# A change to a kernel

A Trainium2 kernel in raw Bass. Each change is traced through the code before it is run; then its result is given, and at the end why.

## The inputs

From the reference program:

~~~python
kernel_name = 'mk_audio_tower_d1_tok_audfeat768_r4_4eade9'
~~~

The reference program's inputs, by name, type and shape:

~~~text
x: float32 [128, 125, 192]
L0_tok_gamma: float32 [192]
L0_tok_beta: float32 [192]
L0_tok_w: float32 [192]
L0_tok_b: float32 [1]
L0_attn_w_qkv: float32 [192, 2304]
L0_attn_w_out: float32 [768, 192]
L0_attn_b_out: float32 [192]
L0_ffn_shared_gate: float32 [192, 384]
L0_ffn_shared_up: float32 [192, 384]
L0_ffn_shared_down: float32 [384, 192]
L0_ffn_routed_gate: float32 [3, 192, 384]
L0_ffn_routed_up: float32 [3, 192, 384]
L0_ffn_routed_down: float32 [3, 384, 192]
L0_ffn_router_w: float32 [192, 3]
L0_ffn_routing_bias: float32 [3]
~~~

## The kernel

This version passes the check below. Parts that the changes do not touch are left out, as marked.

~~~python
from contextlib import ExitStack
import concourse.bass as bass
from concourse import mybir
ALU = mybir.AluOpType
ACT = mybir.ActivationFunctionType
F32 = mybir.dt.float32
F32R = mybir.dt.float32r
F16 = mybir.dt.float16
I16 = mybir.dt.int16
U32 = mybir.dt.uint32
AX_X = mybir.AxisListType.X
LN_EPS = 1e-5
HEADS = 12
DH = 64
TOPK = 2
class Group:
    def __init__(self, reg, off=0):
        self.reg, self.off = reg, off
# ... lines 19 to 25 left out
def wait(eng, sem, g, per, k):
    v = g.count(per, k)
    if not isinstance(v, int) or v > 0:
        eng.wait_ge(sem, v)
def wait_apart(eng, sem, g, per, k, passed):
    wait(eng, sem, g, per, k)
    eng.sem_inc(passed, 1)
def audio_tower_kernel(nc, x, gamma, beta, tok_w, tok_b, w_qkv, w_out, b_out, sh_gate, sh_up, sh_down,
                       rt_gate, rt_up, rt_down, router_w, routing_bias, out):
    B, N, D = x.shape
    KEEP = int(N * 0.7)
    GB = 4
    NG = B // GB
    TOK = GB * KEEP
    NT = 3
    TT = TOK // NT
    D1 = 128
    D2 = D - D1
    INNER = HEADS * DH
    E = rt_gate.shape[0]
    NE = E + 1
    I = sh_gate.shape[1]
    IC = I // 128
# ... lines 49 to 59 stand in the diff
    PIECE = 768
    NPQ = 3 * INNER // PIECE
    NPW = WC // PIECE
    PIECES = [2, 0, 1] + list(range(NPQ, NPW))
    SCALE = DH ** -0.5
    assert TOK % NT == 0 and TOK <= 512 and NE * IC == UNITS and 2 * I == PIECE and E == 3 and TOPK == 2
    PAIRS = [(b, t) for b in range(GB) for t in range(NT)
             if b * KEEP < (t + 1) * TT and (b + 1) * KEEP > t * TT]
    NP = len(PAIRS)
    with ExitStack() as ctx:
        def sb(name, shape, dt=F32):
            return ctx.enter_context(nc.sbuf_tensor(name, shape, dt))
        def sem(name):
            return ctx.enter_context(nc.semaphore(name))
# ... lines 74 to 78 left out
        ident = sb("ident", [128, 128])
# ... lines 80 to 99 left out
        mask = sb("mask", [N, NP, TT], F16)
        h = sb("h", [TT, NT, D])
        hb = sb("hb", [TT, NT, D])
        h2 = sb("h2", [TT, NT, D])
        acc = sb("acc", [TT, NT, D])
        xn = sb("xn", [TT, NT, D])
        xs = sb("xs", [TT, NT, 3 * 128], F32R)
        lst = sb("lst", [TT, NT, 6])
        lmv = sb("lmv", [TT, NT, 2])
        lrs = sb("lrs", [TT, NT])
        xT = sb("xT", [128, 3, TOK], F32R)
# ... lines 111 to 127 stand in the diff
            "p (r a n) -> p r a n", r=2, a=2)
        spare = hT[:, :, :].rearrange("p c n -> p (c n)")[:, 4 * PIECE:4 * PIECE + 2 * D]
        wrow, brow = spare[:, 0:D], spare[:, D:2 * D]
        z = sb("z", [TT, NT, E])
        rjunk = sb("rjunk", [TT, E, D])
# ... lines 133 to 138 left out
        cw = sb("cw", [TT, NT, E])
        ps = ctx.enter_context(nc.psum_tensor("ps", [128, 8, 512], F32))
        GU0 = 4
# ... lines 142 to 152 stand in the diff
        S = {n: sem("s_" + n) for n in names}
        def bank(k, parts, cols):
# ... lines 155 to 160 stand in the diff
            wait(eng, S["prj_d"], g, len(DVE_OUT), d)
# ... lines 162 to 167 stand in the diff
            def bcast(dst, src, done):
                sp.dma_start(dst, src.partition_broadcast(128)).then_inc(S[done], 16)
            def load_x(g):
                v = g.index()
                src = x[v * GB:v * GB + GB] if isinstance(v, int) else x[bass.ds(v * GB, GB), :, :]
                sp.dma_start(xt[:, :, :], src.rearrange("b n d -> n b d")).then_inc(S["ld_x"], 16)
            def load_piece(k):
                if k >= 2:
                    if k - 2 < NPQ:
                        sp.wait_ge(S["w_los_d"], k - 1)
                    else:
                        sp.wait_ge(S["w_los_p"], k - 1 - NPQ)
                if k < NPQ:
                    c = PIECES[k]
                    parts = [(w_qkv[:, PIECE * c:PIECE * (c + 1)], 0, PIECE)]
                else:
                    e = k - NPQ
                    gt, up = (sh_gate, sh_up) if e == 0 else (rt_gate[e - 1], rt_up[e - 1])
                    parts = [(gt, 0, I), (up, I, 2 * I)]
                for w, a, b in parts:
                    sp.dma_start(stage[:, k % 2, 0, a:b], w[0:D1, :]).then_inc(S[f"ld_w{k % 2}"], 16)
                    sp.dma_start(stage[0:D2, k % 2, 1, a:b], w[D1:D, :]).then_inc(S[f"ld_w{k % 2}"], 16)
                    sp.dma_start(stage[D2:2 * D2, k % 2, 1, a:b], w[D1:D, :]).then_inc(S[f"ld_w{k % 2}"], 16)
            def store(g):
                wait_apart(sp, S["comb"], g, CS, CS, S["passed_s"])
                v = g.index()
                flat = out.rearrange("b k d -> (b k) d")
# ... lines 195 to 206 stand in the diff
            bcast(wrow, tok_w, "ld_const")
            bcast(brow, beta, "ld_const")
            sp.dma_start(score0[:, 1:2], tok_b.partition_broadcast(128)).then_inc(S["ld_const"], 16)
# ... lines 210 to 213 left out
            sp.dma_start(rjunk[:, :, :].rearrange("q e d -> q (e d)"),
                         router_w.rearrange("d e -> (d e)").partition_broadcast(TT)).then_inc(S["ld_bias"], 16)
            for k in range(2, NPQ):
                load_piece(k)
            sp.dma_start(w_o[:, :, :], w_out.rearrange("(c p) d -> p c d", p=128)).then_inc(S["ld_small"], 16)
            sp.dma_start(w_down[:, 0, :, :], sh_down.rearrange("(c p) d -> p c d", p=128)).then_inc(S["ld_small"], 16)
# ... lines 220 to 222 left out
            sp.wait_ge(S["f_dot"], GB)
# ... lines 224 to 228 left out
            def step(g, ffn, nxt, nxt2):
                if nxt2:
                    wait_apart(sp, S["f_dot"], g + 1, GB, GB, S["passed_s"])
# ... lines 232 to 234 left out
                if nxt:
# ... lines 236 to 238 left out
            with sp.Fori(2, NG - 2) as i:
# ... lines 240 to 243 left out
            sp.wait_ge(S["st_out"], 16 * NG)
        @block.tensor
        def _(pe):
# ... lines 247 to 253 stand in the diff
                last.then_inc(S["f_bc"], 1)
            def select(g):
                wait(pe, S["f_mask"], g, GB, GB)
                for t in range(NT):
                    mine = [n for n, (b, u) in enumerate(PAIRS) if u == t]
                    for n in mine:
                        last = mm(ps[0:TT, 3, 4 * t:4 * t + 1], mask[:, n, :], token[:, PAIRS[n][0]:PAIRS[n][0] + 1],
                                  start=(n == mine[0]), stop=(n == mine[-1]))
                last.then_inc(S["f_sel"], 1)
            def to_features(banks, done):
                for k in range(3):
                    for t in range(NT):
                        last = mm(ps[:, banks[k], t * TT:(t + 1) * TT], xs[:, t, 128 * k:128 * (k + 1)].bitcast(F32),
                                  ident[0:TT, 0:TT], start=True, stop=True, is_transpose=True)
                    last.then_inc(done, 1)
# ... lines 269 to 279 stand in the diff
                for n in range(NPR):
                    bk = GU0 + n % 4
                    if n < 4:
                        wait(pe, S["comb"], g + -2, CS, CS)
                    else:
                        m = n - 4
                        if m in DVE_OUT:
# ... lines 287 to 298 stand in the diff
                        dst = bank(bk, TT, VH)
                    for k, (hl, wc, xk) in enumerate(TERMS):
                        w = half[hl]
                        if n >= NV:
                            last = mm(dst, w[:, wc, 128 * c:128 * (c + 1)], xT[:, xk, :], start=(k == 0), stop=(k == 4))
                        else:
                            c0 = 2 * INNER + VH * f
                            last = mm(dst, xT[:, xk, TT * t:TT * (t + 1)], w[:, wc, c0:c0 + VH],
                                      start=(k == 0), stop=(k == 4))
                    last.then_inc(S["prj"], 1)
                    if n == 5 and rows is not None:
                        rank_rows(rows)
# ... lines 311 to 329 stand in the diff
                    last = mm(ps[0:KEEP, 2, k * KEEP:(k + 1) * KEEP], p[:, u % 2, k, :], ident[0:KEEP, 0:KEEP],
                              start=True, stop=True, is_transpose=True)
                last.then_inc(S["t_pe"], 1)
            def weigh_v(g, u, ranked=False):
                wait(pe, S["pte"], g, UNITS, u + 1)
                if u == 0:
# ... lines 336 to 345 stand in the diff
                if c == 0:
                    wait(pe, S["yev_a"], g, 2, 2)
                    wait(pe, S["yev_d"], g, 1, 1)
                    if g.reg is None and g.off == 0:
                        pe.wait_ge(S["w_his"], NPW)
                        pe.wait_ge(S["w_los_p"], NPW - NPQ)
                if c == 0 and projected:
                    copied(pe, g + 1, NPR - 1)
                if c == 0 and not projected:
                    wait(pe, S["comb"], g, CS, 0)
                if c >= 2:
                    wait(pe, S["hts"], g, HC, c - 1)
                e, ic = divmod(c, IC)
                for up in range(2):
                    dst = bank(GU0 + 2 * (c % 2) + up, 128, TOK)
                    c0 = 3 * INNER + e * 2 * I + up * I + 128 * ic
                    for k, (hl, wc, xk) in enumerate(TERMS):
# ... lines 363 to 373 stand in the diff
                    for c in range(IC):
                        ex = 2 * pair + e
# ... lines 376 to 400 stand in the diff
                        last.then_inc(S["wo_pe"], 1)
# ... lines 402 to 407 stand in the diff
                    if attn and s < UNITS:
                        scores(g, s)
                    if nxt and s == 0:
                        select(g + 1)
                    if ffn and s >= 1:
# ... lines 413 to 415 left out
                    if attn and s >= 2:
                        weigh_v(g, s - 2, nxt)
                if ffn:
                    down(g + -1, 0)
                if attn:
# ... lines 421 to 433 stand in the diff
                    project(g + 1, g + 2 if nxt2 else None, g)
                elif attn:
                    experts_to_features(g)
# ... lines 437 to 450 left out
        def _(act):
            af = nc.scalar.activation
            def split_weights(k):
# ... lines 454 to 456 left out
                af(w_hi[:, :, PIECE * c:PIECE * (c + 1)], stage[:, k % 2, :, :], ACT.Copy).then_inc(S["w_his"], 1)
            def high_part_tokens(g):
                wait(act, S["x_norm"], g, 1, 1)
                wait(act, S["yt_pe"], g + -1, 3, 0)
                af(xs[:, :, 0:D], xn[:, :, :], ACT.Copy).then_inc(S["x_hi"], 1)
            def high_part_experts(g, nxt):
                wait(act, S["y_norm"], g, 1, 1)
                if nxt:
                    wait(act, S["xt_pe"], g + 1, 3, 3)
                af(xs[:, :, 0:D], xn[:, :, :], ACT.Copy).then_inc(S["y_hi"], 1)
            def centre(g):
                wait(act, S["f_negmu"], g, 1, 1)
                wait(act, S["f_dot"], g, GB, 0)
                for b in range(GB):
                    af(xc[:, b, :], xt[:, b, :], ACT.Identity, bias=neg_mean[:, b:b + 1]).then_inc(S["f_xc"], 1)
            def features(dst, k, bk, src, g, done):
                wait(act, src, g, 3, k + 1)
                af(dst[:, k, :], bank(bk, 128, TOK), ACT.Copy).then_inc(done, 1)
# ... lines 475 to 489 stand in the diff
                    wait(act, S["pv_pe"], g, UNITS, u - 1)
                af(pT[:, u % 2, :, :], bank(2, KEEP, HU * KEEP).rearrange("q (a n) -> q a n", a=HU),
                   ACT.Copy).then_inc(S["pte"], 1)
            def tanh_gate(g, c):
                wait(act, S["gate_pe"], g, HC, c + 1)
                if c >= 2:
# ... lines 496 to 503 stand in the diff
            def step(g, ffn, nxt, nxt2, attn=True):
                for s in range(UNITS + 1):
                    if ffn and s >= 1:
                        tanh_gate(g + -1, s - 1)
                    if attn and s < UNITS:
# ... lines 509 to 526 stand in the diff
                    for n in ACT_OUT[0:5]:
                        projected(g + 1, n)
                if attn:
                    high_part_experts(g, nxt)
                if nxt:
                    for n in ACT_OUT[5:11]:
                        projected(g + 1, n)
                if attn:
                    features(yT, 0, 2, S["yt_pe"], g, S["yev_a"])
                    features(yT, 2, 1, S["yt_pe"], g, S["yev_a"])
                if nxt:
# ... lines 538 to 542 left out
            split_weights(0)
            centre(first)
            for k in range(1, NPQ):
# ... lines 546 to 553 stand in the diff
            step(first + 1, True, True, True)
            with act.Fori(2, NG - 2) as i:
                step(Group(i), True, True, True)
# ... lines 557 to 560 left out
        def _(dve):
            v = nc.vector
            def split_low(k):
                dve.wait_ge(S["w_his"], k + 1)
                c = PIECES[k]
                v.tensor_tensor(w_lo[:, :, PIECE * c:PIECE * (c + 1)], stage[:, k % 2, :, :],
                                w_hi[:, :, PIECE * c:PIECE * (c + 1)].bitcast(F32), ALU.subtract).then_inc(S["w_los_d"], 1)
# ... lines 568 to 588 left out
            def rank(g, b):
# ... lines 590 to 593 left out
                v.tensor_scalar(junk[:, 0, :], row, s, None, ALU.is_gt, ALU.add,
                                accum_out=rk[:, 0, b:b + 1]).then_inc(S["f_rank"], 1)
# ... lines 596 to 598 left out
            def masks(g):
# ... lines 600 to 607 left out
                for b in range(GB):
                    mine = [n for n, (c, t) in enumerate(PAIRS) if c == b]
# ... lines 610 to 612 left out
            def kept_numbers(g):
                wait(dve, S["f_sel"], g, 1, 1)
                wait(dve, S["f_row"], g, 1, 1)
                wait(dve, S["ld_h"], g, 16 * NT, 0)
                v.tensor_tensor(idx[:, :], ps[0:TT, 3, 0:4 * NT].rearrange("q (t c) -> q t c", c=4)[:, :, 0], row0[:, :],
                                ALU.add).then_inc(S["f_idx"], 1)
                wait(dve, S["f_idx"], g, 1, 1)
                v.tensor_scalar(row0[:, :], row0[:, :], float(GB * N), None, ALU.add).then_inc(S["f_row"], 1)
            def ln_stats(src, g, k):
                for t in range(NT):
                    v.bn_stats(lst[:, t, :], src[:, t, :]).then_inc(S[k + "_bn"], 1)
                wait_apart(dve, S[k + "_bn"], g, NT, NT, S["passed_d"])
                for t in range(NT):
                    v.bn_aggr(lmv[:, t, :], lst[:, t, :]).then_inc(S[k + "_aggr"], 1)
            def normalise(src, g, k, other, split):
                wait(dve, S[k + "_rstd"], g, 1, 1)
                wait(dve, S[other + "_hi"], split, 1, 1)
                wait(dve, S[other + "_lo"], split, 1, 1)
                for t in range(NT):
                    last = v.tensor_scalar(xn[:, t, :], src[:, t, :], lmv[:, t, 0:1], lrs[:, t:t + 1],
                                           ALU.subtract, ALU.mult)
                last.then_inc(S[k + "_norm"], 1)
            def features(dst, bk, src, g, done):
                wait(dve, src, g, 3, 2)
                v.tensor_copy(dst[:, 1, :], bank(bk, 128, TOK)).then_inc(done, 1)
# ... lines 638 to 672 stand in the diff
                v.scalar_tensor_tensor(out=t, in0=t, scalar=1.0, in1=bank(GU0 + 2 * (c % 2), 128, TOK), op0=ALU.add,
                                       op1=ALU.mult).then_inc(S["silus"], 1)
            def hidden(g, c):
                wait(dve, S["silus"], g, HC, c + 1)
                wait(dve, S["up_pe"], g, HC, c + 1)
                v.scalar_tensor_tensor(out=hT[:, c, :], in0=th[:, c % 2, :], scalar=0.5,
# ... lines 679 to 688 stand in the diff
                wait(dve, S["dn_pe"], g, 2 * NT, n + 1)
# ... lines 690 to 715 stand in the diff
                    wait(dve, S["y_norm"], g, 1, 1)
                for e in range(E):
                    n = t * E + e
                    wait(dve, S["rdot"], g, E * NT, n - E + 1)
                    v.tensor_tensor_reduce(out=rjunk[:, e, :], in0=xn[:, t, :], in1=w_router[0:TT, e, :], scale=1.0,
                                           scalar=0.0, op0=ALU.mult, op1=ALU.add,
                                           accum_out=z[:, t, e:e + 1]).then_inc(S["rdot"], 1)
            def router_logits(g):
                wait(dve, S["rdot"], g, E * NT, E * NT)
                v.tensor_tensor(z[:, :, :], z[:, :, :], bias_r[0:TT, :].unsqueeze(1).to_broadcast([TT, NT, E]),
                                ALU.add).then_inc(S["rz"], 1)
            def router_probs(g):
                wait(dve, S["rexp"], g, 1, 1)
                v.tensor_scalar(ez[:, :, :], ez[:, :, :], 1.0, None, ALU.add).then_inc(S["rone"], 1)
                wait(dve, S["rone"], g, 1, 1)
                v.reciprocal(pr[:, :, :], ez[:, :, :]).then_inc(S["rprob"], 1)
            def router_share(g):
                wait(dve, S["rkeep"], g, 4, 4)
                v.reciprocal(rden[:, :], den[:, :, 1]).then_inc(S["rden_s"], 1)
            def step(g, ffn, nxt, nxt2, attn=True):
                for s in range(UNITS + 1):
                    if attn and s == 1 and (g.reg is not None or g.off > 0):
                        router_probs(g + -1)
                    if attn and s == 4 and (g.reg is not None or g.off > 0):
                        router_share(g + -1)
# ... lines 741 to 800 stand in the diff
                if nxt:
                    projected(g + 1, 3)
                if attn:
                    normalise(h2, g, "y", "x", g + 1 if nxt else g)
                    router_dots(g, 0)
                    router_dots(g, 1)
                if nxt:
# ... lines 808 to 831 left out
            v.tensor_tensor(score0[:, 0:1], score0[:, 0:1], score0[:, 1:2], ALU.add).then_inc(S["c_s0"], 1)
# ... lines 833 to 841 left out
            split_low(0)
            score_dots(first)
            split_low(1)
            dve.wait_ge(S["c_mask"], 2 + NP + 1)
# ... lines 846 to 848 left out
            v.memset(row0[:, :], 0.0).then_inc(S["f_row"], 1)
            kept_numbers(first)
            for k in range(2, NPQ):
                split_low(k)
            dve.wait_ge(S["ld_h"], 16 * NT)
# ... lines 854 to 860 stand in the diff
                if n == 11:
                    for b in range(GB):
                        rank(first + 1, b)
# ... lines 864 to 872 left out
        def _(pool):
            q = nc.gpsimd
            q.memset(ident[:, :], 0.0).then_inc(S["c_ident"], 1)
# ... lines 876 to 890 left out
            def score_rstd(g):
                wait(pool, S["f_aggr"], g, GB, GB)
                wait(pool, S["f_scale"], g, 1, 0)
                q.tensor_tensor(rstd[:, :], mv[:, :, 1], eps[0:N, 0:GB], ALU.add).then_inc(S["f_eps"], 1)
                wait(pool, S["f_eps"], g, 1, 1)
                q.tensor_tensor(rstd[:, :], rstd[:, :], neg_half[0:N, 0:GB], ALU.pow).then_inc(S["f_rstd"], 1)
            def ln_rstd(g, k):
                wait(pool, S[k + "_aggr"], g, NT, NT)
                q.tensor_tensor(lrs[:, :], lmv[:, :, 1], eps[0:TT, 0:NT], ALU.add).then_inc(S[k + "_eps"], 1)
                wait(pool, S[k + "_eps"], g, 1, 1)
                q.tensor_tensor(lrs[:, :], lrs[:, :], neg_half[0:TT, 0:NT], ALU.pow).then_inc(S[k + "_rstd"], 1)
            def low_part(g, k):
                wait(pool, S[k + "_hi"], g, 1, 1)
                q.tensor_tensor(xs[:, :, D:D + D2], xn[:, :, D1:D], xs[:, :, D1:D].bitcast(F32), ALU.subtract)
                q.tensor_tensor(xs[:, :, 2 * 128:3 * 128], xn[:, :, 0:D1], xs[:, :, 0:D1].bitcast(F32),
                                ALU.subtract).then_inc(S[k + "_lo"], 1)
            def gather(g):
                wait(pool, S["f_idx"], g, 1, 1)
                wait(pool, S["hbs"], g, 1, 0)
                wait_apart(pool, S["x_norm"], g, 1, 0, S["passed_p"])
# ... lines 911 to 919 stand in the diff
                q.tensor_tensor(hb[:, :, :], h[:, :, :], bias_o[0:TT, :].unsqueeze(1).to_broadcast([TT, NT, D]),
                                ALU.add).then_inc(S["hbs"], 1)
            def router_pick(g):
                wait(pool, S["rprob"], g, 1, 1)
                wait(pool, S["comb"], g, CS, 0)
                p0, p1, p2 = (pr[:, :, e] for e in range(E))
                q.tensor_tensor(cmp[:, :, 0], p0, p1, ALU.subtract)
                q.tensor_tensor(cmp[:, :, 1], p0, p2, ALU.subtract)
                q.tensor_tensor(cmp[:, :, 2], p1, p2, ALU.subtract).then_inc(S["rcmp"], 1)
                wait_apart(pool, S["rcmp"], g, 4, 1, S["passed_p"])
                q.tensor_scalar(cmp[:, :, 0:3], cmp[:, :, 0:3], 0.0, None, ALU.is_ge).then_inc(S["rcmp"], 1)
                wait_apart(pool, S["rcmp"], g, 4, 2, S["passed_p"])
                q.tensor_scalar(cmp[:, :, 3:6], cmp[:, :, 0:3], -1.0, 1.0, ALU.mult, ALU.add).then_inc(S["rcmp"], 1)
# ... lines 933 to 935 left out
                q.tensor_tensor(keep[:, :, 2], cmp[:, :, 1], cmp[:, :, 2], ALU.mult).then_inc(S["rcmp"], 1)
                wait_apart(pool, S["rcmp"], g, 4, 4, S["passed_p"])
                q.tensor_scalar(keep[:, :, :], keep[:, :, :], -1.0, 1.0, ALU.mult, ALU.add).then_inc(S["rkeep"], 1)
                wait(pool, S["rkeep"], g, 4, 1)
                q.tensor_tensor(keep[:, :, :], keep[:, :, :], pr[:, :, :], ALU.mult).then_inc(S["rkeep"], 1)
                wait(pool, S["rkeep"], g, 4, 2)
                q.tensor_tensor(den[:, :, 0], keep[:, :, 0], keep[:, :, 1], ALU.add).then_inc(S["rkeep"], 1)
                wait(pool, S["rkeep"], g, 4, 3)
                q.tensor_tensor(den[:, :, 1], den[:, :, 0], keep[:, :, 2], ALU.add).then_inc(S["rkeep"], 1)
                wait(pool, S["rden_s"], g, 1, 1)
                q.tensor_tensor(cw[:, :, :], keep[:, :, :], rden[:, :].unsqueeze(2).to_broadcast([TT, NT, E]),
                                ALU.mult).then_inc(S["cws"], 1)
            def split_low(k):
                pool.wait_ge(S["w_his"], k + 1)
                c = PIECES[k]
                q.tensor_tensor(w_lo[:, :, PIECE * c:PIECE * (c + 1)], stage[:, k % 2, :, :],
                                w_hi[:, :, PIECE * c:PIECE * (c + 1)].bitcast(F32), ALU.subtract).then_inc(S["w_los_p"], 1)
            def step(g, ffn, nxt, nxt2, attn=True):
                if nxt:
                    gather(g + 1)
                if ffn:
                    router_pick(g + -1)
                else:
                    for k in range(NPQ, NPW):
                        split_low(k)
# ... lines 961 to 967 stand in the diff
                    ln_rstd(g, "y")
                if nxt:
                    residual_bias(g + 1)
                if attn:
                    low_part(g, "y")
            first = Group(None)
# ... lines 974 to 980 stand in the diff
            residual_bias(first)
            step(first, False, True, True)
# ... lines 983 to 1009 left out
~~~

## The check

Each version is built for the chip and then run in the instruction-level simulator with its race detector on. The run must end, and the outputs must be finite and agree with the reference within bounds. A version can fail by a data race, a semaphore race, a deadlock, NaN or inf, wrong values, a read of memory that it has not written, or a refusal by the build. The simulator fills memory that was never written with NaN and refuses most reads of bytes that still belong to an earlier tile.

## Change 1, to the kernel above

~~~diff
--- before.py
+++ after.py
@@ -49,11 +49,9 @@
     HC = NE * IC
     QK = 2 * INNER // 128
     OC = INNER // 128
-    HU = 4
-    UNITS = GB * HEADS // HU
-    PH = HEADS // 2
+    HU = GB
+    UNITS = HEADS
     VH = INNER // 2
-    VW = DH + 1
     NV = 2 * NT
     NPR = NV + QK
     WC = 3 * INNER + NE * 2 * I
@@ -111,17 +109,14 @@
         yT = sb("yT", [128, 3, TOK], F32R)
         qk = sb("qk", [128, QK, TOK])
         oT = qk[:, 0:OC, :]
-        v1 = sb("v1", [KEEP, GB, HEADS, VW])
-        def pairs_of(u):
-            return [divmod(HU * (u // 2) + i, PH) for i in range(HU)]
+        v1 = sb("v1", [KEEP, GB, INNER])
+        vt = sb("vt", [TT, NT, INNER])
         p = sb("p", [KEEP, 2, HU, KEEP])
         pT = sb("pT", [KEEP, 2, HU, KEEP])
         mx = sb("mx", [KEEP, 2, HU])
+        nmx = sb("nmx", [KEEP, 2, HU])
+        psum = sb("psum", [KEEP, 2, HU])
         rsum = sb("rsum", [KEEP, 2, HU])
-        o_v = sb("o_v", [128, GB * PH * 2 * DH])
-        o = o_v[0:KEEP, :].rearrange("q (n d) -> q n d", d=2 * DH)
-        vt = o_v[0:TT, 0:NT * HEADS * VW].rearrange("q (t n) -> q t n", t=NT)
-        vth = o_v[0:TT, 0:NT * HEADS * VW].rearrange("q (t a d) -> q t a d", t=NT, a=HEADS)
         hT = sb("hT", [128, HC, TOK])
         th = sb("th", [128, 2, TOK])
         stage = hT[:, :, :].rearrange("p c n -> p (c n)")[:, 0:4 * PIECE].rearrange(
@@ -142,11 +137,11 @@
         names = """ld_const ld_bias ld_w0 ld_w1 ld_x st_out ld_small
             c_ident c_mask c_ones c_neg c_gw c_bw c_s0 c_rw w_his w_los_d w_los_p
             f_bn f_aggr f_negmu f_eps f_rstd f_xc f_dot f_scale f_score f_bc f_rank f_rk f_mask
-            f_sel f_row f_idx ld_h ld_v v_ones hbs
+            f_sel f_row f_idx ld_h ld_v hbs
             x_bn x_aggr x_eps x_rstd x_norm x_hi x_lo
             y_bn y_aggr y_eps y_rstd y_norm y_hi y_lo
             xt_pe xev_a xev_d prj prj_a prj_d
-            s_pe smax ssub sexp t_pe pte pv_pe orec onm ot_pe oev_a oev_d wo_pe h2s
+            s_pe smax snmx sexp srec pnm t_pe pte pv_pe oev_a oev_d wo_pe h2s
             yt_pe yev_a yev_d gate_pe up_pe tanhs silus hts dn_pe comb
             passed_d passed_p passed_s
             rdot rz rexp rone rprob rcmp rkeep rden_s cws""".split()
@@ -155,6 +150,9 @@
             return ps[0:parts, k, 0:cols]
         DVE_OUT = [n for n in range(NPR) if n % 4 == 3]
         ACT_OUT = [n for n in range(NPR) if n % 4 != 3]
+        def qk_chunk(n):
+            c, k = divmod(n - NV, 2)
+            return OC * k + c
         def copied(eng, g, n):
             d, a = sum(m <= n for m in DVE_OUT), sum(m <= n for m in ACT_OUT)
             wait(eng, S["prj_a"], g, len(ACT_OUT), a)
@@ -162,6 +160,8 @@
         TERMS = [("lo", 0, 0), ("hi", 0, 2), ("lo", 1, 1), ("hi", 1, 1), ("hi", 0, 0)]
         half = {"hi": w_hi, "lo": w_lo}
         CS = 4 * NT
+        def tile_and_pair(n):
+            return [(0, 0), (1, 0), (0, 1), (1, 1), (2, 0), (2, 1)][n]
         block = ctx.enter_context(nc.Block())
         @block.sync
         def _(sp):
@@ -195,12 +195,11 @@
                 dst = flat[v * TOK:(v + 1) * TOK] if isinstance(v, int) else flat[bass.ds(v * TOK, TOK), :]
                 sp.dma_start(dst.rearrange("(t q) d -> q t d", t=NT), acc[:, :, :]).then_inc(S["st_out"], 16)
             def align_v(g):
-                wait_apart(sp, S["v_ones"], g, 1, 1, S["passed_s"])
                 wait_apart(sp, S["prj_a"], g, len(ACT_OUT), sum(n < NV for n in ACT_OUT), S["passed_s"])
                 wait_apart(sp, S["prj_d"], g, len(DVE_OUT), sum(n < NV for n in DVE_OUT), S["passed_s"])
                 for b, t in PAIRS:
                     lo, hi = max(b * KEEP, t * TT), min((b + 1) * KEEP, (t + 1) * TT)
-                    sp.dma_start(v1[lo - b * KEEP:hi - b * KEEP, b, :, :].rearrange("q a d -> q (a d)"),
+                    sp.dma_start(v1[lo - b * KEEP:hi - b * KEEP, b, :],
                                  vt[lo - t * TT:hi - t * TT, t, :]).then_inc(S["ld_v"], 16)
             load_x(Group(None))
             bcast(gw[:, :], gamma, "ld_const")
@@ -247,7 +246,7 @@
             mm = nc.tensor.matmul
             def rank_rows(g):
                 wait(pe, S["f_score"], g, 1, 1)
-                wait(pe, S["xev_d"], g + -1, 1, 1)
+                wait(pe, S["h2s"], g + -2, 2, 2)
                 for b in range(GB):
                     last = mm(ps[0:N, 3, b * N:(b + 1) * N], score[:, 2, b:b + 1].to_broadcast([N, N]),
                               ident[0:N, 0:N], start=True, stop=True, is_transpose=True)
@@ -269,11 +268,9 @@
             def tokens_to_features(g):
                 wait(pe, S["x_hi"], g, 1, 1)
                 wait(pe, S["x_lo"], g, 1, 1)
+                wait(pe, S["sexp"], g, HU * UNITS, 0)
                 wait(pe, S["pte"], g, UNITS, 0)
-                wait(pe, S["onm"], g, UNITS, 0)
-                wait(pe, S["oev_a"], g, OC // 2, 0)
-                wait(pe, S["f_idx"], g, 1, 1)
-                to_features((2, 3, 0), S["xt_pe"])
+                to_features((0, 1, 2), S["xt_pe"])
             def project(g, rows, experts):
                 wait(pe, S["xev_a"], g, 2, 2)
                 wait(pe, S["xev_d"], g, 1, 1)
@@ -287,12 +284,12 @@
                             wait(pe, S["prj_d"], g, len(DVE_OUT), DVE_OUT.index(m) + 1)
                         else:
                             wait(pe, S["prj_a"], g, len(ACT_OUT), ACT_OUT.index(m) + 1)
-                    if g.reg is None and g.off == 0 and (n == 0 or n >= NV and (n - NV) % (PIECE // 128) == 0):
-                        k = 1 if n == 0 else 2 + (n - NV) // (PIECE // 128)
+                    if g.reg is None and g.off == 0 and n in (0, NV, NV + 1):
+                        k = 1 if n == 0 else 2 + n - NV
                         pe.wait_ge(S["w_his"], k)
                         pe.wait_ge(S["w_los_d"], k)
                     if n >= NV:
-                        c = n - NV
+                        c = qk_chunk(n)
                         dst = bank(bk, 128, TOK)
                     else:
                         t, f = divmod(n, 2)
@@ -311,19 +308,20 @@
                     if n == 13 and experts is not None:
                         experts_to_features(experts)
             def scores(g, u):
+                c, r = u // 2, DH * (u % 2)
+                if u % 2 == 0:
+                    copied(pe, g, NV + 2 * c + 1)
                 if u == 0:
-                    copied(pe, g, NPR - 1)
                     wait(pe, S["yev_d"], g + -1, 1, 1)
                     wait(pe, S["yev_a"], g + -1, 2, 2)
                 if u >= 2:
-                    wait(pe, S["ssub"], g, UNITS, u - 1)
-                r = DH * (u % 2)
-                for i, (b, c) in enumerate(pairs_of(u)):
-                    last = mm(ps[0:KEEP, u % 2, i * KEEP:(i + 1) * KEEP], qk[r:r + DH, c, KEEP * b:KEEP * (b + 1)],
-                              qk[r:r + DH, QK // 2 + c, KEEP * b:KEEP * (b + 1)], start=True, stop=True)
+                    wait(pe, S["sexp"], g, HU * UNITS, HU * (u - 1))
+                for b in range(GB):
+                    last = mm(ps[0:KEEP, u % 2, b * KEEP:(b + 1) * KEEP], qk[r:r + DH, c, KEEP * b:KEEP * (b + 1)],
+                              qk[r:r + DH, OC + c, KEEP * b:KEEP * (b + 1)], start=True, stop=True)
                 last.then_inc(S["s_pe"], 1)
             def transpose_p(g, u):
-                wait(pe, S["sexp"], g, UNITS, u + 1)
+                wait(pe, S["pnm"], g, UNITS, u + 1)
                 if u > 0:
                     wait(pe, S["pte"], g, UNITS, u)
                 for k in range(HU):
@@ -336,10 +334,11 @@
                     wait(pe, S["ld_v"], g, 16 * NP, 16 * NP)
                 if u == 0 and ranked:
                     wait(pe, S["f_idx"], g + 1, 1, 1)
-                if u > 0:
-                    wait(pe, S["onm"], g, UNITS, u)
-                for i, (b, c) in enumerate(pairs_of(u)):
-                    last = mm(ps[0:KEEP, 3, i * VW:(i + 1) * VW], pT[:, u % 2, i, :], v1[:, b, 2 * c + u % 2, :],
+                c, r = u // 2, DH * (u % 2)
+                if u % 2 == 0 and c > 0:
+                    wait(pe, S["oev_d" if c % 2 else "oev_a"], g, OC // 2, (c + 1) // 2)
+                for b in range(GB):
+                    last = mm(ps[r:r + DH, 3, b * KEEP:(b + 1) * KEEP], v1[:, b, DH * u:DH * (u + 1)], pT[:, u % 2, b, :],
                               start=True, stop=True)
                 last.then_inc(S["pv_pe"], 1)
             def gate_up(g, c, projected):
@@ -363,11 +362,13 @@
                         last = mm(dst, half[hl][:, wc, c0:c0 + 128], yT[:, xk, :], start=(k == 0), stop=(k == 4))
                     last.then_inc(S["up_pe" if up else "gate_pe"], 1)
             def down(g, n):
-                t, pair = divmod(n, 2)
+                t, pair = tile_and_pair(n)
                 if n == 0:
-                    wait(pe, S["hts"], g, HC, HC)
+                    wait(pe, S["hts"], g, HC, HC - 1)
                     if g.reg is None and g.off == 0:
                         pe.wait_ge(S["ld_small"], 16 * (1 + NE))
+                if n == 2:
+                    wait(pe, S["hts"], g, HC, HC)
                 if n >= 4:
                     wait(pe, S["comb"], g, CS, 2 * (n - 3))
                 for e in range(2):
@@ -376,25 +377,17 @@
                         last = mm(ps[0:TT, GU0 + n % 4, D * e:D * (e + 1)], hT[:, ex * IC + c, TT * t:TT * (t + 1)],
                                   w_down[:, ex, c, :], start=(c == 0), stop=(c == IC - 1))
                 last.then_inc(S["dn_pe"], 1)
-            def out_to_features(g, c):
-                if c == 0:
-                    wait(pe, S["onm"], g, UNITS, UNITS)
-                    wait(pe, S["ssub"], g, UNITS, UNITS)
-                if c >= 2:
-                    wait(pe, S["oev_a" if c % 2 == 0 else "oev_d"], g, OC // 2, c // 2)
-                for b in range(GB):
-                    last = mm(ps[:, c % 2, KEEP * b:KEEP * (b + 1)], o[:, b * PH + c, :],
-                              ident[0:KEEP, 0:KEEP], start=True, stop=True, is_transpose=True)
-                last.then_inc(S["ot_pe"], 1)
             def project_out(g, nxt):
                 wait(pe, S["oev_a"], g, OC // 2, OC // 2)
                 wait(pe, S["oev_d"], g, OC // 2, OC // 2)
                 if nxt:
                     wait(pe, S["xev_a"], g + 1, 2, 1)
+                else:
+                    wait(pe, S["sexp"], g, HU * UNITS, HU * UNITS)
                 if g.reg is None and g.off == 0:
                     pe.wait_ge(S["ld_small"], 16 * (1 + NE))
                 for t in range(NT):
-                    dst = ps[0:TT, 1, t * D:(t + 1) * D] if t < NT - 1 else ps[0:TT, 2, 0:D]
+                    dst = ps[0:TT, 3, t * D:(t + 1) * D] if t < NT - 1 else ps[0:TT, 0, 0:D]
                     for c in range(OC):
                         last = mm(dst, oT[:, c, TT * t:TT * (t + 1)], w_o[:, c, :], start=(c == 0), stop=(c == OC - 1))
                     if t >= NT - 2:
@@ -402,6 +395,7 @@
             def experts_to_features(g):
                 wait(pe, S["y_hi"], g, 1, 1)
                 wait(pe, S["y_lo"], g, 1, 1)
+                wait(pe, S["h2s"], g, 2, 2)
                 to_features((2, 0, 1), S["yt_pe"])
             def step(g, ffn, nxt, nxt2, attn=True):
                 for s in range(UNITS + 1):
@@ -421,13 +415,11 @@
                     weigh_v(g, UNITS - 1)
                 if ffn:
                     down(g + -1, 1)
-                for c in range(OC):
-                    if attn:
-                        out_to_features(g, c)
-                    if ffn and c + 2 < 2 * NT:
-                        down(g + -1, c + 2)
                 if nxt:
                     tokens_to_features(g + 1)
+                if ffn:
+                    for n in range(2, 2 * NT):
+                        down(g + -1, n)
                 if attn:
                     project_out(g, nxt)
                 if nxt:
@@ -475,15 +467,17 @@
             def projected(g, n):
                 wait(act, S["prj"], g, NPR, n + 1)
                 if n >= NV:
-                    af(qk[:, n - NV, :], bank(GU0 + n % 4, 128, TOK), ACT.Copy).then_inc(S["prj_a"], 1)
+                    af(qk[:, qk_chunk(n), :], bank(GU0 + n % 4, 128, TOK), ACT.Copy).then_inc(S["prj_a"], 1)
                 else:
                     t, f = divmod(n, 2)
-                    af(vth[:, t, f * 6:f * 6 + 6, 0:DH],
-                       bank(GU0 + n % 4, TT, VH).rearrange("q (a d) -> q a d", d=DH), ACT.Copy).then_inc(S["prj_a"], 1)
+                    af(vt[:, t, VH * f:VH * (f + 1)], bank(GU0 + n % 4, TT, VH), ACT.Copy).then_inc(S["prj_a"], 1)
             def exponentials(g, u):
-                wait(act, S["ssub"], g, UNITS, u + 1)
-                v = p[:, u % 2, :, :]
-                af(v, v, ACT.Exp, scale=SCALE).then_inc(S["sexp"], 1)
+                wait(act, S["snmx"], g, UNITS, u + 1)
+                if u >= 2:
+                    wait(act, S["t_pe"], g, UNITS, u - 1)
+                for b in range(GB):
+                    af(p[:, u % 2, b, :], ps[0:KEEP, u % 2, b * KEEP:(b + 1) * KEEP], ACT.Exp, scale=SCALE,
+                       bias=nmx[:, u % 2, b:b + 1], accum_out=psum[:, u % 2, b:b + 1]).then_inc(S["sexp"], 1)
             def copy_pT(g, u):
                 wait(act, S["t_pe"], g, UNITS, u + 1)
                 if u >= 2:
@@ -496,8 +490,8 @@
                     wait(act, S["hts"], g, HC, c - 1)
                 af(th[:, c % 2, :], bank(GU0 + 2 * (c % 2), 128, TOK), ACT.Tanh, scale=0.5).then_inc(S["tanhs"], 1)
             def out_features(g, c):
-                wait(act, S["ot_pe"], g, OC, c + 1)
-                af(oT[:, c, :], bank(c % 2, 128, TOK), ACT.Copy).then_inc(S["oev_a"], 1)
+                wait(act, S["pv_pe"], g, UNITS, 2 * c + 2)
+                af(oT[:, c, :], bank(3, 128, TOK), ACT.Copy).then_inc(S["oev_a"], 1)
             def router_exp(g):
                 wait(act, S["rz"], g, 1, 1)
                 af(ez[:, :, :], z[:, :, :], ACT.Exp, scale=-1.0).then_inc(S["rexp"], 1)
@@ -509,18 +503,15 @@
                         exponentials(g, s)
                     if attn and s >= 1:
                         copy_pT(g, s - 1)
+                    if nxt and s == 8:
+                        high_part_tokens(g + 1)
+                    if attn and s in (3, 7, 11):
+                        out_features(g, s // 2 - 1)
                     if not ffn and s % 3 == 1 and s < UNITS:
                         split_weights(NPQ + s // 3)
-                if attn:
-                    out_features(g, 0)
-                    out_features(g, 2)
-                if nxt:
-                    high_part_tokens(g + 1)
-                if attn:
-                    out_features(g, 4)
-                if nxt:
-                    features(xT, 0, 2, S["xt_pe"], g + 1, S["xev_a"])
-                    features(xT, 2, 0, S["xt_pe"], g + 1, S["xev_a"])
+                if nxt:
+                    features(xT, 0, 0, S["xt_pe"], g + 1, S["xev_a"])
+                    features(xT, 2, 2, S["xt_pe"], g + 1, S["xev_a"])
                 if nxt2:
                     centre(g + 2)
                 if nxt:
@@ -546,8 +537,8 @@
                 split_weights(k)
             high_part_tokens(first)
             centre(first + 1)
-            features(xT, 0, 2, S["xt_pe"], first, S["xev_a"])
-            features(xT, 2, 0, S["xt_pe"], first, S["xev_a"])
+            features(xT, 0, 0, S["xt_pe"], first, S["xev_a"])
+            features(xT, 2, 2, S["xt_pe"], first, S["xev_a"])
             for n in ACT_OUT:
                 projected(first, n)
             step(first, False, True, True)
@@ -638,35 +629,25 @@
             def projected(g, n):
                 wait(dve, S["prj"], g, NPR, n + 1)
                 if n >= NV:
-                    v.tensor_copy(qk[:, n - NV, :], bank(GU0 + n % 4, 128, TOK)).then_inc(S["prj_d"], 1)
+                    v.tensor_copy(qk[:, qk_chunk(n), :], bank(GU0 + n % 4, 128, TOK)).then_inc(S["prj_d"], 1)
                 else:
                     t, f = divmod(n, 2)
-                    v.tensor_copy(vth[:, t, f * 6:f * 6 + 6, 0:DH],
-                                  bank(GU0 + n % 4, TT, VH).rearrange("q (a d) -> q a d", d=DH)).then_inc(S["prj_d"], 1)
+                    v.tensor_copy(vt[:, t, VH * f:VH * (f + 1)], bank(GU0 + n % 4, TT, VH)).then_inc(S["prj_d"], 1)
             def row_max(g, u):
                 wait(dve, S["s_pe"], g, UNITS, u + 1)
                 v.tensor_reduce(mx[:, u % 2, :], bank(u % 2, KEEP, HU * KEEP).rearrange("q (a m) -> q a m", a=HU),
                                 AX_X, ALU.max).then_inc(S["smax"], 1)
-            def shift_scores(g, u):
                 wait(dve, S["smax"], g, UNITS, u + 1)
                 if u >= 2:
-                    wait(dve, S["t_pe"], g, UNITS, u - 1)
-                v.tensor_tensor(p[:, u % 2, :, :], bank(u % 2, KEEP, HU * KEEP).rearrange("q (a m) -> q a m", a=HU),
-                                mx[:, u % 2, :].unsqueeze(2).to_broadcast([KEEP, HU, KEEP]),
-                                ALU.subtract).then_inc(S["ssub"], 1)
-            def row_sums(g, u):
-                wait(dve, S["pv_pe"], g, UNITS, u + 1)
-                s = bank(3, KEEP, HU * VW).rearrange("q (a d) -> q a d", a=HU)
-                v.reciprocal(rsum[:, u % 2, :], s[:, :, DH]).then_inc(S["orec"], 1)
-            def normalise_out(g, u):
-                s = bank(3, KEEP, HU * VW).rearrange("q (a d) -> q a d", a=HU)
-                wait(dve, S["orec"], g, UNITS, u + 1)
-                if u == 0:
-                    wait(dve, S["ld_v"], g, 16 * NP, 16 * NP)
-                k = HU * (u // 2)
-                v.tensor_tensor(o[:, k:k + HU, DH * (u % 2):DH * (u % 2 + 1)], s[:, :, 0:DH],
-                                rsum[:, u % 2, :].unsqueeze(2).to_broadcast([KEEP, HU, DH]),
-                                ALU.mult).then_inc(S["onm"], 1)
+                    wait(dve, S["sexp"], g, HU * UNITS, HU * (u - 1))
+                v.tensor_scalar(nmx[:, u % 2, :], mx[:, u % 2, :], -SCALE, None, ALU.mult).then_inc(S["snmx"], 1)
+            def normalise_weights(g, u):
+                wait(dve, S["sexp"], g, HU * UNITS, HU * (u + 1))
+                v.reciprocal(rsum[:, u % 2, :], psum[:, u % 2, :]).then_inc(S["srec"], 1)
+                wait(dve, S["srec"], g, UNITS, u + 1)
+                v.tensor_tensor(p[:, u % 2, :, :], p[:, u % 2, :, :],
+                                rsum[:, u % 2, :].unsqueeze(2).to_broadcast([KEEP, HU, KEEP]),
+                                ALU.mult).then_inc(S["pnm"], 1)
             def gated(g, c):
                 wait(dve, S["tanhs"], g, HC, c + 1)
                 t = th[:, c % 2, :]
@@ -679,10 +660,10 @@
                                        in1=bank(GU0 + 2 * (c % 2) + 1, 128, TOK),
                                        op0=ALU.mult, op1=ALU.mult).then_inc(S["hts"], 1)
             def out_features(g, c):
-                wait(dve, S["ot_pe"], g, OC, c + 1)
-                v.tensor_copy(oT[:, c, :], bank(c % 2, 128, TOK)).then_inc(S["oev_d"], 1)
+                wait(dve, S["pv_pe"], g, UNITS, 2 * c + 2)
+                v.tensor_copy(oT[:, c, :], bank(3, 128, TOK)).then_inc(S["oev_d"], 1)
             def combine(g, n):
-                t, pair = divmod(n, 2)
+                t, pair = tile_and_pair(n)
                 if n == 0:
                     wait(dve, S["cws"], g, 1, 1)
                     wait(dve, S["st_out"], g, 16, 0)
@@ -690,26 +671,27 @@
                 bk = ps[0:TT, GU0 + n % 4, :]
                 a = acc[:, t, :]
                 def mine(k):
-                    wait(dve, S["comb"], g, CS, 4 * t + k)
+                    wait(dve, S["comb"], g, CS, k)
+                before = [i for i in range(n) if tile_and_pair(i)[0] == t]
                 if pair == 0:
                     v.tensor_tensor(a, bk[:, 0:D], h2[:, t, :], ALU.add).then_inc(S["comb"], 1)
-                    mine(1)
+                    mine(2 * n + 1)
                     v.scalar_tensor_tensor(out=a, in0=bk[:, D:2 * D], scalar=cw[:, t, 0:1], in1=a, op0=ALU.mult,
                                            op1=ALU.add).then_inc(S["comb"], 1)
                 else:
-                    mine(2)
+                    mine(2 * before[0] + 2)
                     v.scalar_tensor_tensor(out=a, in0=bk[:, 0:D], scalar=cw[:, t, 1:2], in1=a, op0=ALU.mult,
                                            op1=ALU.add).then_inc(S["comb"], 1)
-                    mine(3)
+                    mine(2 * n + 1)
                     v.scalar_tensor_tensor(out=a, in0=bk[:, D:2 * D], scalar=cw[:, t, 2:3], in1=a, op0=ALU.mult,
                                            op1=ALU.add).then_inc(S["comb"], 1)
             def residual(g):
                 wait(dve, S["hbs"], g, 1, 1)
                 wait(dve, S["wo_pe"], g, 2, 1)
-                v.tensor_tensor(h2[:, 0:2, :], ps[0:TT, 1, 0:2 * D].rearrange("q (t d) -> q t d", t=2), hb[:, 0:2, :],
+                v.tensor_tensor(h2[:, 0:2, :], ps[0:TT, 3, 0:2 * D].rearrange("q (t d) -> q t d", t=2), hb[:, 0:2, :],
                                 ALU.add).then_inc(S["h2s"], 1)
                 wait(dve, S["wo_pe"], g, 2, 2)
-                v.tensor_tensor(h2[:, 2, :], ps[0:TT, 2, 0:D], hb[:, 2, :], ALU.add).then_inc(S["h2s"], 1)
+                v.tensor_tensor(h2[:, 2, :], ps[0:TT, 0, 0:D], hb[:, 2, :], ALU.add).then_inc(S["h2s"], 1)
                 wait(dve, S["h2s"], g, 2, 2)
             def router_dots(g, t):
                 if t == 0:
@@ -741,60 +723,43 @@
                     if not attn and s == 0:
                         router_probs(g + -1)
                         router_share(g + -1)
-                    if attn and s >= 3:
-                        row_sums(g, s - 3)
+                    if attn and s >= 1:
+                        normalise_weights(g, s - 1)
                     if ffn and s >= 2:
                         gated(g + -1, s - 2)
-                    if attn and s >= 3:
-                        normalise_out(g, s - 3)
                     if attn and s < UNITS:
                         row_max(g, s)
                     if ffn and s >= 2:
                         hidden(g + -1, s - 2)
-                    if attn and s < UNITS:
-                        shift_scores(g, s)
+                    if attn and s in (5, 9):
+                        out_features(g, s // 2 - 1)
                     if nxt and s == 0:
                         kept_numbers(g + 1)
-                if attn:
-                    row_sums(g, UNITS - 2)
+                    if nxt and s == 5:
+                        wait(dve, S["ld_h"], g + 1, 16 * NT, 16 * NT)
+                        ln_stats(h, g + 1, "x")
+                    if nxt and s == 7:
+                        normalise(h, g + 1, "x", "y", g + -1)
                 if ffn:
                     gated(g + -1, HC - 1)
-                if attn:
-                    normalise_out(g, UNITS - 2)
-                if ffn:
                     hidden(g + -1, HC - 1)
-                if attn:
-                    row_sums(g, UNITS - 1)
-                    normalise_out(g, UNITS - 1)
-                if ffn:
                     combine(g + -1, 0)
-                if nxt:
-                    wait(dve, S["ld_h"], g + 1, 16 * NT, 16 * NT)
-                    ln_stats(h, g + 1, "x")
-                if attn:
-                    out_features(g, 1)
+                if attn:
+                    out_features(g, OC - 1)
                 if ffn:
                     combine(g + -1, 1)
                 if nxt:
-                    normalise(h, g + 1, "x", "y", g + -1)
-                if ffn:
-                    combine(g + -1, 2)
-                if attn:
-                    out_features(g, 3)
-                if ffn:
-                    combine(g + -1, 3)
+                    features(xT, 1, S["xt_pe"], g + 1, S["xev_d"])
                 if nxt2:
                     score_stats(g + 2)
                 if ffn:
-                    combine(g + -1, 4)
-                if attn:
-                    out_features(g, 5)
-                if nxt:
-                    features(xT, 3, S["xt_pe"], g + 1, S["xev_d"])
-                if ffn:
-                    combine(g + -1, 5)
+                    combine(g + -1, 2)
+                    combine(g + -1, 3)
                 if nxt2:
                     score_dots(g + 2)
+                if ffn:
+                    combine(g + -1, 4)
+                    combine(g + -1, 5)
                 if attn:
                     residual(g)
                     ln_stats(h2, g, "y")
@@ -854,7 +819,7 @@
             ln_stats(h, first, "x")
             normalise(h, first, "x", "y", first + -1)
             score_stats(first + 1)
-            features(xT, 3, S["xt_pe"], first, S["xev_d"])
+            features(xT, 1, S["xt_pe"], first, S["xev_d"])
             score_dots(first + 1)
             for n in DVE_OUT:
                 projected(first, n)
@@ -911,9 +876,6 @@
                 for t in range(NT):
                     pool.indirect_dma_start(h[:, t, :], None, x.rearrange("b n d -> (b n) d"),
                                             bass.IndirectOffsetOnAxis(ap=idx[:, t:t + 1], axis=0)).then_inc(S["ld_h"], 16)
-            def ones_of_v(g):
-                wait_apart(pool, S["ot_pe"], g, OC, 0, S["passed_p"])
-                q.memset(vth[:, :, :, DH], 1.0).then_inc(S["v_ones"], 1)
             def residual_bias(g):
                 wait(pool, S["ld_h"], g, 16 * NT, 16 * NT)
                 wait(pool, S["h2s"], g, 2, 0)
@@ -961,7 +923,6 @@
                 if nxt:
                     ln_rstd(g + 1, "x")
                     low_part(g + 1, "x")
-                    ones_of_v(g + 1)
                 if nxt2:
                     score_rstd(g + 2)
                 if attn:
@@ -974,7 +935,6 @@
             score_rstd(first)
             pool.wait_ge(S["ld_bias"], 48)
             gather(first)
-            ones_of_v(first)
             ln_rstd(first, "x")
             low_part(first, "x")
             score_rstd(first + 1)
~~~

### Trace

1. Hunks in order.
   - Constants: `HU = GB`, `UNITS = HEADS`; `PH` and `VW` go.
   - Buffers: `v1` becomes [KEEP, GB, INNER]; new `vt`, `nmx`, `psum`; `o_v` with its views goes.
   - Names: `v_ones ssub orec onm ot_pe` go; `snmx srec pnm` come.
   - New `qk_chunk` and `tile_and_pair`.
   - `align_v`: loses the `v_ones` wait.
   - PE: `rank_rows` waits on `h2s`; tokens go to banks 0, 1, 2; `project` follows the `qk_chunk` order; `scores` runs per head; `transpose_p` waits on `pnm`; `weigh_v` writes transposed output to bank 3; `down` is reordered; `out_to_features` goes; `project_out` uses banks 3 and 0.
   - ACT: `exponentials` reads PSUM with bias and accumulator; `out_features` runs at s = 3, 7, 11.
   - DVE: `row_max` also makes `nmx`; new `normalise_weights`; `out_features` at s = 5, 9 and at the end; `combine` reordered.
   - Pool: `ones_of_v` goes.

2. Constants and space. INNER = 768, so OC = 6 and OC//2 = 3. UNITS was 4*12/4 = 12 and is still 12, so `NE * IC == UNITS` still holds. Per partition `o_v` frees 4*6*128*4 = 12288 bytes, `v1` shrinks by 4*12*4 = 192, and `vt` adds 3*768*4 = 9216. `nmx` and `psum` add 32 bytes each. The total falls.

3. `qk_chunk`: n = 6 gives 0, n = 7 gives 6, n = 8 gives 1, n = 17 gives 11. That is q chunk c followed by k chunk c. `scores` for head u waits `copied(pe, g, NV + 2 * c + 1)`, which covers both. Do the weights arrive in time? `PIECES = [2, 0, 1]`; n = 0 waits 1 (v), n = NV waits 2 (q), n = NV+1 waits 3 (k). One 768-column piece is all of q. This closes at `n in (0, NV, NV + 1)`.

4. Softmax. For u = 0, DVE reads bank 0 into `mx`, waits `smax`, and writes `nmx`. ACT waits `snmx` and issues four Exp instructions with `accum_out`, raising `sexp` by 4. A bias from a [KEEP,1] operand and an accumulator are what ACTIVATE offers. Could PE overwrite bank 0 early? `scores(2)` waits `sexp` at `HU * (u - 1)` = 4, exactly head 0. For u = 2 ACT overwrites `p[:, 0]` only after `t_pe` 1, and DVE overwrites `nmx[:, 0]` only after `sexp` 4. `normalise_weights(0)` waits `sexp` 4, then `srec` 1, and raises `pnm`, on which `transpose_p` waits. The order is complete.

5. `weigh_v` geometry. out[d, q] sums over m of `v1[m, b, 64u + d]` times `pT[m, b, q]`. The output starts at partition 0 for even u and 64 for odd u. Does the odd head's start flag spoil the even head's result? Per the Trainium skill's PSUM page, `first_mm` clears bits, not data, and only in the quadrants written; nothing accumulates here. This is sound.

6. The waits guarding bank 3 in `weigh_v` need exact values. Consumers first. ACT calls `out_features(g, s // 2 - 1)` at s = 3, 7, 11, so chunks 0, 2, 4 raise `oev_a`. DVE does so at s = 5, 9, so chunks 1, 3, followed by `OC - 1` = 5, raising `oev_d`. Each waits `wait(..., S["pv_pe"], g, UNITS, 2 * c + 2)`.

7. The producer: `if u % 2 == 0 and c > 0: wait(pe, S["oev_d" if c % 2 else "oev_a"], g, OC // 2, (c + 1) // 2)`. At u = 2, c = 1, the hazard is with chunk 0, still being read by ACT, whose signal is `oev_a` 1. The line selects `oev_d` because c % 2 is 1, with count (1+1)//2 = 1.
   - For the first group, `oev_d` 1 comes only from DVE `out_features(first, 1)`.
   - That waits `pv_pe` 4, the heads u = 2 and u = 3.
   - `pv_pe` is 2 when PE reaches u = 2.
   So PE waits for a copy of the result it has not yet produced.

8. Could another increment of `oev_d` release it? The only printed raiser is the DVE `out_features`. It is called inside `step` at s = 5, 9 and at the end, and the first step has no earlier group. `Group.count` is left out, but for the first group (`off == 0`) the other printed uses require the plain k; a wait of zero would need k = 0, and k here is 1. The wait is real.

9. Run the engines forward in `step(first, False, True, True)`. PE at s = 3 issues `weigh_v(1)`, so `pv_pe` is 2 and ACT's chunk 0 copy completes at its s = 3, giving `oev_a` 1. PE at s = 4 issues `scores(4)` and reaches `weigh_v(2)`, where it waits for `oev_d` 1. DVE at s = 4 finishes `row_max(4)`. At s = 5 it comes to `row_max(5)`, needing `s_pe` 6, which PE can only raise at s = 5. DVE therefore halts even before its `out_features(g, 1)`. ACT halts in turn, on `snmx` 6. SP and Pool cannot raise `oev_d`. The cycle is closed on every schedule.

10. Does anything fail before that point? `tokens_to_features` drops its `f_idx` wait, but `x_hi` depends on `x_norm`, on `ld_h`, and on `gather`, which waits `f_idx`. Bank 3 after the token selection is held by `wait(pe, S["f_idx"], g + 1, 1, 1)` at u = 0. In the first step `rank_rows` ran inside `project`, ahead of `select(first + 1)`, which waits `f_mask`. `vt` is read by DMAs only after `prj_a` and `prj_d` for the V chunks, and `weigh_v(0)` waits `ld_v`. `oT` chunk 0 overwrites q chunk 0 after both its heads were weighed, hence after their scores. No earlier fault shows.

11. Remaining places, briefly. `project_out` writes bank 3 after both `oev` counts reach 3, and bank 0 after `xev_a` 1 of the next group or, with no next group, after `sexp` at `HU * UNITS`. `combine` with `tile_and_pair` numbers `comb` as 2n + 1 and 2 * before + 2, consistent with issue order. Neither is reached.

12. Weighing. The cycle between PE at `weigh_v(first, 2)` and DVE at `out_features(first, 1)` is certain and comes in the first step. Operands look legal and space shrinks, so a build refusal on rules is unlikely. The forecast is a deadlock.

Verdict before the run: it deadlocks (chance of passing: 3 in 100).

### Result

The version deadlocked.

~~~text
DeadlockException: Deadlock detected!
simulate(): machine quiescent with 44 timeline(s) still parked — deadlock:
  core 0 I-119: parked on SemWait { wait: SyncWait { sync_type: semaphore, id: 155, ant_name: Some("s_prj_a"), wait_mode: sem_ge_imm, wait_value: Some(19), wait_reg: None }, receive_overhead_ns: 0 }
  core 0 I-3232: parked on SemWait { wait: SyncWait { sync_type: semaphore, id: 159, ant_name: Some("s_snmx"), wait_mode: sem_ge_imm, wait_value: Some(6), wait_reg: None }, receive_overhead_ns: 4 }
  core 0 I-431: parked on SemWait { wait: SyncWait { sync_type: semaphore, id: 167, ant_name: Some("s_oev_d"), wait_mode: sem_ge_imm, wait_value: Some(1), wait_reg: None }, receive_overhead_ns: 29 }
  core 0 I-4436: parked on SemWait { wait: SyncWait { sync_type: semaphore, id: 157, ant_name: Some("s_s_pe"), wait_mode: sem_ge_imm, wait_value: Some(6), wait_reg: None }, receive_overhead_ns: 7 }
[cut]
~~~

## Trying a fix

Step 7 found it: I-431 is PE wanting s_oev_d 1; s_snmx 6 and s_s_pe 6 follow. Chunk c - 1 needs the opposite parity. Another cycle waits behind: DVE's moved `normalise` at s = 7 needs Pool's `ln_rstd`, queued behind `w_his` 7, which ACT raises at s = 10.

~~~diff
--- before.py
+++ after.py
@@ -337,5 +337,5 @@
                 c, r = u // 2, DH * (u % 2)
                 if u % 2 == 0 and c > 0:
-                    wait(pe, S["oev_d" if c % 2 else "oev_a"], g, OC // 2, (c + 1) // 2)
+                    wait(pe, S["oev_a" if c % 2 else "oev_d"], g, OC // 2, (c + 1) // 2)
                 for b in range(GB):
                     last = mm(ps[r:r + DH, 3, b * KEEP:(b + 1) * KEEP], v1[:, b, DH * u:DH * (u + 1)], pT[:, u % 2, b, :],
@@ -920,7 +920,10 @@
                 else:
                     for k in range(NPQ, NPW):
+                        if k == NPQ + 2:
+                            ln_rstd(g + 1, "x")
                         split_low(k)
                 if nxt:
-                    ln_rstd(g + 1, "x")
+                    if ffn:
+                        ln_rstd(g + 1, "x")
                     low_part(g + 1, "x")
                 if nxt2:
~~~

Odd c now waits `oev_a` 1, 2, 3 and even c `oev_d` 1, 2, matching chunks 0 to 4. In the first step Pool splits pieces 3 and 4, takes `x_aggr` from DVE's s = 5, then splits 5 and 6, so `normalise` at s = 7 is fed. Both refill counts, `w_los_p` 1 and 2, keep their timing. Each step still calls `ln_rstd` once. Left-out SP and DVE lines remain the risk. Chance of passing: 84 in 100.

The patched version passed the check.

The run confirms that the patched lines pass the check; no chip ran them, and neither hunk was tried alone, so the Pool hunk's need is not proven by a run. "Each step still calls `ln_rstd` once" is false: the first step calls it for "x" and for "y". The patch cures the fault. Its Pool hunk gives up no order that could have been had: ACT raises `w_his` 6 only at its s = 7, after `exponentials(7)`, which needs DVE's `row_max(7)`, and that stands behind the `bn_aggr` instructions of s = 5. So pieces 5 and 6 could not be split before `x_aggr` in any case.

## Why change 1 failed

The rule comes from the code's in-order engine queues: a wait may not need work queued behind it. Before the change `weigh_v` waited `onm` u, a signal of the units already weighed, so its wait for bank 3 always looked back.

The Pool hunk follows the same rule, here across engines. Pool did all four `split_low` before `ln_rstd`, and the last stands behind ACT's s = 10. DVE would stop at s = 7 in `normalise`. ACT would then stop at s = 8, in `exponentials(8)`, which needs DVE's `row_max(8)`, so it would not reach s = 10. The kernel before the change normalised after the loop and had no such cycle. No run showed this cycle alone; it is read from the printed lines.

A chip would hang too, as the Trainium skill's page on debugging hangs lists unsatisfiable semaphore waits as a cause.

The trace in hindsight. The forecast was right, by the right cause. Step 7 decided it, and the halts that step 9 derives match the message.

Step 10 has false words: "In the first step `rank_rows` ran inside `project`, ahead of `select(first + 1)`". The `project` inside that step takes `g + 2` and follows the s loop. DVE's `rank(first + 1, b)` stands before the step, so that ranking belongs to the start-up lines, partly left out.

The trace never followed Pool's `split_low` loop against the moved `high_part_tokens` and `normalise`, so it missed the second cycle, which the patched version lacks. Step 8 rested on the left-out `Group.count`; the printed wait value 1 settles that doubt.

To carry over. When copies of one bank alternate between two engines, check that each reuse wait is met only after the read of the previous contents, and that its signal and count need no work queued behind the wait. When work moves into an earlier loop trip, also follow every in-order queue that feeds it for waits on later trips.
